# A change to a kernel

A Trainium2 kernel in Tile. Each change is traced through the code before it is run; then its result is given, and at the end why.

## The inputs

From the reference program:

~~~python
kernel_name = 'mk_hybrid_d1_jaxref_r8_484a71'
~~~

The reference program's inputs, by name, type and shape:

~~~text
L0_attn_a_x: float32 [4, 256, 512]
L0_attn_a_w_attn: float32 [1536, 512]
L0_attn_a_w_proj: float32 [512, 512]
L0_attn_a_adapter_wte: float32 [10, 512]
L0_attn_a_gating: float32 [1]
L0_attn_b_in_proj_w: float32 [18560, 512]
L0_attn_b_conv_w: float32 [10240, 1, 4]
L0_attn_b_conv_b: float32 [10240]
L0_attn_b_dt_bias: float32 [128]
L0_attn_b_A_log: float32 [128]
L0_attn_b_D: float32 [128]
L0_attn_b_norm_w: float32 [8192]
L0_attn_b_out_w: float32 [512, 8192]
L0_ffn_weight: float32 [512, 512]
L0_ffn_bias: float32 [512]
L0_ffn_centroids: float32 [64, 512]
L0_ffn_assignments: int32 [512]
~~~

## The kernel

This version passes the check below. Parts that the changes do not touch are left out, as marked.

~~~python
from contextlib import ExitStack
import numpy as np
import concourse.bass as bass
import concourse.tile as tile
from concourse import mybir
from concourse._compat import with_exitstack
F32 = mybir.dt.float32
F32R = mybir.dt.float32r
BF16 = mybir.dt.bfloat16
I32 = mybir.dt.int32
U32 = mybir.dt.uint32
AF = mybir.ActivationFunctionType
ALU = mybir.AluOpType
AX = mybir.AxisListType
PSUM = bass.MemoryType.PSUM
DRAM = bass.MemoryType.DRAM
P = 128
B, L, C = 4, 256, 512
NT = B * L
TT = NT // P
KC = C // P
NH, HD = 32, 16
NA = 10
H, PD, N, G = 128, 64, 128, 8
INTER = H * PD
NB = INTER // P
GB = NB // G
NCL = 64
FH = (NCL + C) // 2
EPS = 1e-5
# ... lines 31 to 43 stand in the diff
        c[: v.shape[0], COLS[name][0] : COLS[name][1]] = v
    r = np.arange(P)
    put("ident", np.eye(P, dtype=np.float32))
    upper = (r[None, :] >= r[:, None]).astype(np.float32)
    put("tri", np.concatenate([upper, np.ones((P, P), np.float32), upper], 1))
    put("neg", np.where(r[None, :] > r[:, None], -1e30, 0.0).astype(np.float32))
    theta = (
        np.float32(1.0)
        / np.float32(10000.0) ** (np.arange(0, HD, 2, dtype=np.float32) / np.float32(HD))
    ).astype(np.float32)
    angle = np.outer(np.arange(L, dtype=np.float32), theta).astype(np.float32)
# ... lines 55 to 60 left out
    put("idx", r[:, None].astype(np.float32))
    return c
@with_exitstack
def hybrid_kernel(
    ctx: ExitStack,
    tc: tile.TileContext,
    x_in, cst, wq, wk, wv, wte, wproj, gating,
    win, wdt, wout, nw, cw, cb, dskip, dtb, alog,
    ffw, ffb, asg, out,
):
    nc = tc.nc
    load = nc.sync.dma_start
    keep = ctx.enter_context(tc.tile_pool(name="keep", bufs=1))
    dram = ctx.enter_context(tc.tile_pool(name="dram", bufs=1, space=DRAM))
# ... lines 75 to 81 stand in the diff
    nc.vector.memset(ones, 1.0)
    stat = ctx.enter_context(tc.tile_pool(name="stat", bufs=4))
# ... lines 84 to 96 stand in the diff
            self.rstd = keep.tile([P, TT], F32, name=f"{name}rs")
        def stats(self, t):
            st = stat.tile([P, 6], F32, name="st", tag="st")
            nc.vector.bn_stats(st, x[:, t, :])
            nc.vector.bn_aggr(self.mv[:, t, :], st)
        def root(self, a, b):
            r = self.rstd[:, a:b]
            nc.scalar.activation(r, self.mv[:, a:b, 1], AF.Sqrt, bias=eps)
            nc.vector.reciprocal(r, r)
        def turned(self, t, xn, tr, xs):
            nc.vector.tensor_scalar(
                xn, x[:, t, :], self.mv[:, t, 0:1], self.rstd[:, t : t + 1],
                ALU.subtract, ALU.mult,
            )
            for k in range(KC):
                nc.tensor.transpose(tr[:, k, :], xn[:, k * P : (k + 1) * P], ident)
            split(xs, tr)
    class Feed:
        def __init__(self, name, w1, p2):
# ... lines 116 to 120 left out
            idx = t("i", [NCL, 1])
# ... lines 122 to 134 left out
        def tile(self, t, xs, halves):
            p2 = self.p2
            pa, pb = halves
            for j, o in enumerate(halves):
                mm3(o, [[v[:, k, :] for v in xs] for k in range(KC)],
                    [[v[:, k, j, :] for v in self.w] for k in range(KC)])
            small = lambda n, w: p2.tile([P, w], F32, name=f"{self.name}{n}", tag=f"f{n}")
            nm = small("nm", 1)
            nc.vector.tensor_reduce(nm, pa[:, :NCL], AX.X, ALU.max, negate=True)
            nc.vector.tensor_scalar(nm, nm, 10.0, None, ALU.mult)
            e, se = small("e", NCL), small("se", 1)
            nc.scalar.activation(e, pa[:, :NCL], AF.Exp, bias=nm, scale=10.0, accum_out=se)
            nc.vector.reciprocal(se, se)
            hit, sel = small("hit", NCL), small("sel", 1)
            nc.vector.tensor_scalar(hit, e, se, 0.01, ALU.mult, ALU.is_gt)
            nc.vector.tensor_reduce(sel, hit, AX.X, ALU.max)
            nc.vector.tensor_tensor(self.hits, self.hits, hit, ALU.max)
            new = self.new[:, t, :]
            m = FH - NCL
            nc.vector.tensor_tensor(new[:, :m], pa[:, NCL:], self.bias[:, :m], ALU.add)
            nc.vector.tensor_tensor(new[:, m:], pb, self.bias[:, m:], ALU.add)
            nc.vector.scalar_tensor_tensor(new, new, sel, x[:, t, :], ALU.mult, ALU.add)
        def select(self, cnt, rows):
            nc.tensor.matmul(cnt, self.hits, ones, start=True, stop=True)
            csel = self.p2.tile([NCL, P], BF16, name=f"{self.name}c", tag="fc")
            nc.vector.tensor_scalar(csel, cnt, 0.5, None, ALU.is_gt)
            nc.tensor.matmul(rows, csel, self.onehot, start=True, stop=True)
# ... lines 162 to 169 stand in the diff
            p2 = pool("a2", 2)
            p3 = pool("a3", 3)
            ps = pool("a_m", 2, space=PSUM)
# ... lines 173 to 179 stand in the diff
            negb = w1.tile([P, P], BF16, name="negb")
            gate_s = w1.tile([P, 1], F32, name="gate_s")
            wp_s = [w1.tile([P, KC, C], F32R, name=f"wp{j}") for j in range(2)]
            norm = Norm("a")
            def weights(w, src, tag):
                for k in range(0, KC, 2):
                    r = p2.tile([P, 2, C], F32, name="ar", tag=tag)
                    load(r, src[:, k : k + 2, :])
                    for j in range(2):
                        split([v[:, k + j, :] for v in w], r[:, j, :])
            def normed(norm, t):
                xn = p1.tile([P, C], F32, name="axn", tag="axn")
                tr = ps.tile([P, KC, P], F32, name="tr", tag="m")
                xs = [p2.tile([P, KC, P], F32R, name=f"axs{j}", tag=f"axs{j}") for j in range(2)]
                norm.turned(t, xn, tr, xs)
                return xs
            def projected(xs, w):
                pq = ps.tile([P, C], F32, name="pq", tag="m")
                mm3(pq, [[v[:, k, :] for v in xs] for k in range(KC)],
                    [[v[:, k, :] for v in w] for k in range(KC)])
                return pq
            def rotated(pq, c, f, name):
                pv = pq.rearrange("p (h d) -> p h d", h=NH)
# ... lines 203 to 209 stand in the diff
                nc.vector.tensor_tensor(t2[:, :, :hd], pv[:, :, hd:], sin[:, :, :hd], ALU.mult)
                nc.vector.tensor_tensor(t2[:, :, hd:], pv[:, :, :hd], sin[:, :, hd:], ALU.mult)
                r = p2.tile([P, NH, HD], F32, name=name, tag=name)
                nc.gpsimd.tensor_tensor(r, t1, t2, ALU.add)
                return r
            NS = 3
            stacks = [[w1.tile([P, 8, 4, HD], F32R, name=f"st{f}{i}") for i in range(NS)] for f in range(2)]
# ... lines 217 to 220 left out
            HI = (slice(0, 2), slice(0, 3, 2))
            LO = (2, 1)
            def stacked(src, f, n=P):
# ... lines 224 to 226 left out
                nc.scalar.copy(st[:n, :, HI[f], :], v.to_broadcast([n, 8, 2, HD]))
                nc.gpsimd.tensor_tensor(
                    st[:n, :, LO[f], :], src, st[:n, :, 0, :].bitcast(F32), ALU.subtract
                )
                return st.rearrange("p h s d -> p (h s d)").bitcast(F32)
            wte_s = p1.tile([P, KC, 80], F32, name="wte_s", tag="t2")
            wt = [p1.tile([P, KC, 80], F32R, name=f"wt{j}") for j in range(2)]
            akbd = w1.tile([P, 4, 4, 2 * NA], F32R, name="akbd")
            def adapter_weights():
# ... lines 236 to 242 stand in the diff
                    pk[:20].rearrange("p (b e d) -> p b e d", e=2, d=HD), bdk, ALU.mult,
                )
                for q in range(4):
                    s = stacked(ak[:20, q * 8 : q * 8 + 8, :], 1, 20)
                    tr = ps.tile([P, 4, 2 * NA], F32, name="tra", tag="m")
                    for j in range(4):
                        nc.tensor.transpose(tr[:, j, :], s[:20, j * P : (j + 1) * P], ident[:20, :20])
                    nc.scalar.copy(akbd[:, q], tr)
            avbd = w1.tile([80, 4, P], F32, name="avbd")
            def adapter_values():
                pv = ps.tile([80, C], F32, name="pv", tag="m")
                mm3(pv, [[v[:, k, :] for v in wt] for k in range(KC)],
                    [[v[:, k, :] for v in wv_s] for k in range(KC)])
                nc.vector.tensor_tensor(
                    avbd,
                    pv.rearrange("p (s c) -> p s c", s=4),
                    col("bdv")[:80].unsqueeze(1).to_broadcast([80, 4, P]),
                    ALU.mult,
                )
            vs = [w1.tile([P, 2, C + HD], F32, name=f"av{i}") for i in range(2)]
            for v in vs:
# ... lines 264 to 276 stand in the diff
                for f in range(2):
                    o = p2.tile([P, 4, L], F32R, name=f"pc{f}", tag=f"pc{f}")
                    for c in range(2):
                        s = stacked(qk[b, c, f][:, q * 8 : q * 8 + 8, :], f)
                        tr = ps.tile([P, 4, P], F32, name="trp", tag="m")
                        for j in range(4):
                            nc.tensor.transpose(tr[:, j, :], s[:, j * P : (j + 1) * P], ident)
                        cs = slice(c * P, (c + 1) * P)
# ... lines 285 to 296 stand in the diff
            def begin(b):
                state[b] = {
                    "as": p2.tile([P, 2, NH, NA], F32, name="as"),
                    "rs": p2.tile([P, 2, NH], F32, name="rs"),
                    "y": p1.tile([P, 2, C], F32, name="y"),
                    "ya": p1.tile([P, 2, C], F32, name="ya"),
                    "yT": [p1.tile([P, KC, L], F32R, name=f"yT{j}") for j in range(2)],
                }
            def scores(b, u):
                qT, kT = turned_[b, u // 2]
                rs = state[b]["rs"]
                es_ = [p2.tile([P, 4, (c + 1) * P], F32, name=f"e{c}", tag=f"e{c}") for c in range(2)]
                for c in range(2):
                    n = (c + 1) * P
                    for pr in range(2):
                        rows = slice(64 * pr, 64 * pr + 64)
                        sc = ps_s.tile([P, 2, L], F32, name="sc", tag="sc")
# ... lines 314 to 331 left out
            def turn(es_):
                e0, e1 = (
                    p2.tile([P, 4, (2 - c) * P], F32, name=f"eT{c}", tag=f"eT{c}") for c in range(2)
# ... lines 335 to 343 left out
            def weigh(b, u, eT):
                v = vs[b % 2]
                py = ps_y.tile([P, L], F32, name="py", tag="py")
# ... lines 347 to 361 left out
            def gathered(b, u, ys):
                tr = ps.tile([P, 2, 4, 32], F32, name="try", tag="m")
                for c in range(2):
                    nc.tensor.transpose(
                        tr[:, c].rearrange("p h d -> p (h d)"), ys[:, c * P : (c + 1) * P], ident
                    )
                st = state[b]
                ry = p2.tile([P, 2, 4], F32, name="ry")
                nc.vector.reciprocal(ry, st["rs"][:, :, 4 * u : 4 * u + 4])
                nc.vector.tensor_tensor(
                    st["y"][:, :, 64 * u : 64 * u + 64].rearrange("p c (h d) -> p c h d", h=4),
                    tr[:, :, :, :HD], ry.unsqueeze(3).to_broadcast([P, 2, 4, HD]), ALU.mult,
                )
            def adapted(b):
                st = state[b]
                sc = st["as"].rearrange("p c h a -> p (c h) a")
                wide = lambda v: v.unsqueeze(2).to_broadcast([P, 2 * NH, NA])
                nm = p1.tile([P, 2 * NH], F32, name="anm")
                nc.vector.tensor_reduce(nm, sc, AX.X, ALU.max, negate=True)
                nc.gpsimd.tensor_tensor(sc, sc, wide(nm), ALU.add)
                yield
                nc.scalar.activation(sc, sc, AF.Exp, scale=float(4.0 / np.sqrt(np.float32(C))))
                sa = p1.tile([P, 2 * NH], F32, name="asum")
                nc.vector.tensor_reduce(sa, sc, AX.X, ALU.add)
                nc.vector.reciprocal(sa, sa)
                nc.vector.tensor_scalar(sa, sa, gate_s, None, ALU.mult)
                nc.gpsimd.tensor_tensor(sc, sc, wide(sa), ALU.mult)
                yield
                for c in range(2):
                    pt = ps.tile([80, 4, P], F32, name="pt", tag="m")
                    for s in range(4):
                        h = c * NH + s * 8
                        nc.tensor.transpose(
                            pt[:, s, :], sc[:, h : h + 8, :].rearrange("p h a -> p (h a)"), ident
                        )
                    paT = p1.tile([80, 4, P], F32, name="paT")
                    nc.scalar.copy(paT, pt)
                    pa = ps.tile([P, C], F32, name="pya", tag="m")
# ... lines 400 to 406 left out
            def closed(b, k):
                st = state[b]
                y = st["y"][:, :, k * P : (k + 1) * P]
                nc.vector.tensor_tensor(y, y, st["ya"][:, :, k * P : (k + 1) * P], ALU.add)
                tr = ps.tile([P, L], F32, name="try2", tag="m")
                for c in range(2):
                    nc.tensor.transpose(tr[:, c * P : (c + 1) * P], y[:, c, :], ident)
                split([v[:, k, :] for v in st["yT"]], tr)
            def ended(b):
                st = state.pop(b)
                for c in range(2):
                    po = ps.tile([P, C], F32, name="po", tag="m")
                    cs = slice(c * P, (c + 1) * P)
                    mm3(po, [[v[:, k, cs] for v in st["yT"]] for k in range(KC)],
                        [[v[:, k, :] for v in wp_s] for k in range(KC)])
                    t = 2 * b + c
                    nc.vector.tensor_tensor(x[:, t, :], x[:, t, :], po, ALU.add)
# ... lines 424 to 430 stand in the diff
            load(con, cst[:, :NCOL_KEEP])
            wpool = inner.enter_context(tc.tile_pool(name="a_p", bufs=1))
            wq_s, wk_s, wv_s = (
                [wpool.tile([P, KC, C], F32R, name=f"{v}{j}") for j in range(2)] for v in ("wq", "wk", "wv")
            )
            for t in range(2):
# ... lines 437 to 460 stand in the diff
            for i in range(n + 3):
                if i < n:
                    b, u = divmod(i, 8)
# ... lines 464 to 474 stand in the diff
                    b, u = divmod(i - 2, 8)
                    yss[i - 2] = weigh(b, u, eTs.pop(i - 2))
                if 3 <= i:
                    b, u = divmod(i - 3, 8)
                    gathered(b, u, yss.pop(i - 3))
                    if u == 6:
                        for k in range(3):
                            closed(b, k)
                    if u == 7:
                        closed(b, 3)
                        ended(b)
                        if feed is not None:
                            for t in (2 * b, 2 * b + 1):
                                feed.norm.stats(t)
                            feed.norm.root(2 * b, 2 * b + 2)
                            slow += [fed(feed, t) for t in (2 * b, 2 * b + 1)]
                if i < n and i % 2 == 0 and (i // 2) % 4 < 3:
                    b, u = divmod(i, 8)
# ... lines 493 to 500 stand in the diff
                    slow += [fed(feed, t) for t in range(4)]
                for j in list(jobs):
                    if next(j, 0) == 0:
                        jobs.remove(j)
                for _ in range(2):
                    if slow and next(slow[0], 0) == 0:
                        slow.pop(0)
# ... lines 508 to 529 stand in the diff
            def fetch(i):
                if i < NW and i not in raws:
                    raws[i] = pw.tile([P, KC, P], F32, name="wr", tag="wr", bufs=3)
                    load(raws[i], win[i])
            def prepare(i):
                for n in range(i, i + 3):
                    fetch(n)
                if i < NW and i not in pieces:
                    pieces[i] = [pw.tile([P, KC, P], F32R, name=f"w{j}", tag=f"w{j}") for j in range(2)]
                    split(pieces[i], raws.pop(i))
            def project(w):
                pp = ps_p.tile([P, NT], F32, name="pp", tag="pp")
                for half in range(2):
                    cols = slice(half * 512, half * 512 + 512)
                    mm3(pp[:, cols], [[v[:, k, :] for v in w] for k in range(KC)],
                        [[v[:, k, cols] for v in xs] for k in range(KC)])
                return pp
            wdt_s = pw.tile([P, KC, P], F32, name="wdt_s", tag="wr", bufs=3)
# ... lines 548 to 553 stand in the diff
            load(a_s, alog)
            nc.scalar.activation(a_s, a_s, AF.Exp)
            prepare(0)
            prepare(1)
            cw_s = w1.tile([P, NB + 2 * G, 4], F32, name="cw_s")
            load(cw_s, cw)
            cb_s = w1.tile([P, NB + 2 * G], F32, name="cb_s")
            load(cb_s, cb)
            nw_s = w0.tile([P, NB], F32, name="nw_s")
# ... lines 563 to 574 stand in the diff
            pp = project(wd)
            reset = p2.tile([P, NT], F32, name="reset", tag="sq")[:, :512]
            nc.gpsimd.memset(reset, 1.0)
            nc.gpsimd.memset(reset.rearrange("p (c i) -> p c i", i=P)[:, :, 0:1], 0.0)
            for half in range(2):
                hs = slice(half * 512, half * 512 + 512)
                qs = slice(half * 4, half * 4 + 4)
                bs = slice(half * 2, half * 2 + 2)
                dtile = lambda n, j: po_.tile([P, 512], F32, name=n, tag=f"wo{j}", bufs=GB)
# ... lines 584 to 586 left out
                nc.vector.scalar_tensor_tensor(e, v, -1.0, v, ALU.mult, ALU.min)
# ... lines 588 to 606 left out
                first = cum.rearrange("p (b c i) -> p b c i", b=2, c=2)[:, :, 0, :]
# ... lines 608 to 610 left out
                tr = ps.tile([P, 4, P], F32, name="trd", tag="m")
                for q in range(4):
                    nc.tensor.transpose(tr[:, q, :], cum[:, q * P : (q + 1) * P], ident)
                nc.scalar.copy(
                    col_t[:, :, bs, 0:2].rearrange("p h b c -> p b c h"),
                    tr.rearrange("p (b c) h -> p b c h", b=2),
                )
                tr = ps.tile([P, 2, P], F32, name="trs", tag="m")
                for q in range(2):
                    nc.tensor.transpose(tr[:, q, :], suf[:, q, :], ident)
                nc.scalar.copy(col_t[:, :, bs, 2].rearrange("p h b -> p b h"), tr)
                tr = ps.tile([P, 4, P], F32, name="trd", tag="m")
                for q in range(4):
# ... lines 624 to 630 stand in the diff
                av = acc.rearrange("p (b t) -> p b t", b=B)
                pv = pp.rearrange("p (b t) -> p b t", b=B)
                for tap in range(3):
                    d = 3 - tap
                    nc.vector.scalar_tensor_tensor(
                        av[:, :, d:], pv[:, :, : L - d], cw_s[:, ch, tap : tap + 1], av[:, :, d:],
                        ALU.mult, ALU.add,
                    )
                nc.scalar.activation(acc, acc, AF.Silu)
                return acc
            def scores(bt, ct):
                gm = p2.tile([P, B, 3, P], F32, name="gm", tag="gm")
                for b in range(B):
# ... lines 644 to 657 left out
            def differences(h, r):
# ... lines 659 to 666 left out
                nc.vector.tensor_tensor(
                    e[:, :, 1, :], rv[:, :, 1, :],
                    col_t[:, h, :, 2:3].to_broadcast([P, B, P]), ALU.subtract,
# ... lines 670 to 672 left out
            def weighted(e, gm):
                nc.vector.tensor_tensor(e, e, gm, ALU.mult)
            def turned(n, x2):
                xd = p2.tile([P, TT, P], F32, name="xd", tag="xd", bufs=1)
                for half in range(2):
                    hs = slice(half * 4, half * 4 + 4)
                    tr = ps.tile([P, 4, P], F32, name="trx", tag="m")
                    for q in range(4):
                        c = half * 4 + q
# ... lines 682 to 688 stand in the diff
                return xd
            def product(xd, es2):
                py = ps_y.tile([P, B, L], F32, name="pyy", tag="pyy")
                for b in range(B):
                    for k in range(2):
                        for hh in range(2):
                            d = slice(hh * PD, (hh + 1) * PD)
                            nc.tensor.matmul(
                                py[d, b, k * P :], xd[:, 2 * b + k, d],
                                es2[hh][:, b, 2 * k : 2 if k == 0 else 3, :].rearrange("p s i -> p (s i)"),
                                start=(k == 0), stop=(k == 1),
# ... lines 700 to 719 stand in the diff
                load(r, wout[g * GB + k])
                n = g * GB + k
                w = [po_.tile([P, C], F32R, name=f"wo{j}", tag=f"wo{j}", bufs=GB) for j in range(2)]
                nc.scalar.activation(w[0], r, AF.Copy, scale=nw_s[:, n : n + 1])
                nc.vector.scalar_tensor_tensor(
                    w[1], r, nw_s[:, n : n + 1], w[0].bitcast(F32), ALU.mult, ALU.subtract
                )
                return w
            def root(sq):
                pq = ps.tile([P, TT], F32, name="pqs", tag="m")
                for t in range(TT):
                    nc.tensor.matmul(
                        pq[:, t : t + 1], sq[:, t * P : (t + 1) * P], ones[:, 0:1], start=True, stop=True
                    )
                rg = po_.tile([P, TT], F32, name="rg", tag="rg")
# ... lines 735 to 755 stand in the diff
                order += [("x", n), ("g", n)]
                if n % GB == 6 and n // GB + 1 < G:
                    order.append(("b", n // GB + 1))
                if n % GB == 7 and n // GB + 1 < G:
                    order.append(("c", n // GB + 1))
            at = {v: i for i, v in enumerate(order)}
            def projected(kind, n):
                i = at[kind, n]
                prepare(i + 1)
                prepare(i + 2)
                return project(pieces.pop(i))
            bt = conv(projected("b", 0), NB, "gb", 3)
            ct = conv(projected("c", 0), NB + G, "gb", 3)
            gms = {0: scores(bt, ct)}
            rr = {h: rows(h) for h in range(2)}
            stage, sqs, wos, rgs, todo = {}, {}, {}, {}, []
            recalled = []
            PER = {1: 2, 2: 2, 3: 2, 4: 1, 5: 1}
            for i in range(NB + 1):
                g, gi = divmod(i, GB)
                if i < NB:
                    x2 = conv(projected("x", i), i, "x2", 2)
                if 1 <= i <= NB:
                    m = i - 1
                    px2, gt, xd, em = stage.pop(m)
                    py = product(xd, em)
                    sq = sqs.get(m // GB)
                    sqs[m // GB] = gated(m, px2, gt, py, sq)
                if i < NB:
                    pp = projected("g", i)
                    gt = p2.tile([P, NT], F32, name="gt", tag="gt", bufs=1)
                    nc.scalar.activation(gt, pp, AF.Silu)
                    em = []
                    for h in (2 * i, 2 * i + 1):
                        em.append(differences(h, rr.pop(h)))
# ... lines 791 to 802 stand in the diff
                        bt = conv(projected("b", g + 1), NB + g + 1, "gb", 3)
                    if gi == 7 and g + 1 < G:
                        ct = conv(projected("c", g + 1), NB + G + g + 1, "gb", 3)
                        gms[g + 1] = scores(bt, ct)
# ... lines 807 to 850 stand in the diff
        return np.ascontiguousarray(w.T.reshape(-1, P, w.shape[0]).transpose(1, 0, 2))
    wa = f["attn_a_w_attn"]
    wte = np.tile(f["attn_a_adapter_wte"], (8, 1))
    wi = f["attn_b_in_proj_w"]
    order = [2 * NB, 2 * NB + G]
    for n in range(NB):
        order += [NB + n, n]
        g, gi = divmod(n, GB)
        if g + 1 < G and gi == 6:
            order.append(2 * NB + g + 1)
        if g + 1 < G and gi == 7:
            order.append(2 * NB + G + g + 1)
    blocks = wi[: (2 * NB + 2 * G) * P].reshape(-1, P, KC, P)[order]
# ... lines 864 to 889 left out
def kernel(**inputs):
# ... lines 891 to 894 left out
    for name, a in arrange(inputs).items():
        arrays[f"in_{name}_dram"] = a
        args.append(
            nc.dram_tensor(
# ... lines 899 to 901 left out
    args.append(nc.dram_tensor("out_0_dram", (NT, C), F32, kind="ExternalOutput").ap())
# ... lines 903 to 906 left out
~~~

## The check

Each version is built for the chip and then run in the instruction-level simulator with its race detector on. The run must end, and the outputs must be finite and agree with the reference within bounds. A version can fail by a data race, a semaphore race, a deadlock, NaN or inf, wrong values, a read of memory that it has not written, or a refusal by the build. The simulator fills memory that was never written with NaN and refuses most reads of bytes that still belong to an earlier tile. Tile gives a tile its slot at its first write; tiles of one tag take their slots in the order in which the code first writes them, while other ready work may be reordered; a deadlock over slots is found when the kernel is built. The race detector takes semaphore waits and drains, with what follows from them, as order. Queue order serves between TensorE's matmuls and transposes, except in the row-tile case below; on another engine it does not order a compute instruction's write after an earlier compute instruction's read, whatever the distance. It also counts as data races, when nothing orders them, two engines on one PSUM bank and 32-partition quadrant, reads included; two matmuls from different row tiles of one tiling mode into one bank and quadrant; and two Pool instructions in which different Q7 cores both read or both write the same 16 partitions, the cores being counted from each operand's start partition. A wait on an engine's compute instruction covers its earlier compute instructions. Most reads of SBUF or PSUM bytes last written under another tensor's name are refused, padding included.

## Change 1, to the kernel above

~~~diff
--- before.py
+++ after.py
@@ -31,13 +31,13 @@
 COLS = {}
 _at = 0
 for _name, _w in (
-    ("ident", 128), ("tri", 384), ("neg", 128), ("rot", 128),
-    ("bdk", 2), ("bdv", 128), ("idx", 1),
+    ("ident", 128), ("neg", 128), ("rot", 128), ("bdk", 2), ("bdv", 128), ("idx", 1), ("tri", 384),
 ):
     COLS[_name] = (_at, _at + _w)
     _at += _w
 NCOL = _at
-NCOL_KEEP = COLS["tri"][1]
+NCOL_KEEP = COLS["ident"][1]
+NCOL_ATTN = COLS["bdv"][1]
 def constants():
     c = np.zeros((P, NCOL), np.float32)
     def put(name, v):
@@ -75,7 +75,6 @@
     x = keep.tile([P, TT, C], F32, name="x")
     con = keep.tile([P, NCOL_KEEP], F32, name="con")
     ident = con[:, : COLS["ident"][1]]
-    tri = con[:, COLS["tri"][0] : COLS["tri"][1]]
     eps = keep.tile([P, 1], F32, name="eps")
     nc.vector.memset(eps, EPS)
     ones = keep.tile([P, P], F32, name="ones")
@@ -84,13 +83,13 @@
     def split(hl, v):
         nc.scalar.copy(hl[0], v)
         nc.vector.tensor_tensor(hl[1], v, hl[0].bitcast(F32), ALU.subtract)
-    def mm3(o, ls, rs):
+    def mm3(o, ls, rs, first=True, last=True):
         n = len(ls)
         for k in range(n):
             (lh, ll), (rh, rl) = ls[k], rs[k]
-            nc.tensor.matmul(o, lh, rh, start=(k == 0), stop=False)
+            nc.tensor.matmul(o, lh, rh, start=(first and k == 0), stop=False)
             nc.tensor.matmul(o, lh, rl, start=False, stop=False)
-            nc.tensor.matmul(o, ll, rh, start=False, stop=(k == n - 1))
+            nc.tensor.matmul(o, ll, rh, start=False, stop=(last and k == n - 1))
     class Norm:
         def __init__(self, name):
             self.mv = keep.tile([P, TT, 2], F32, name=f"{name}mv")
@@ -162,8 +161,9 @@
             self.mask = rows.bitcast(U32)
         def take(self, t):
             nc.vector.copy_predicated(x[:, t, :], self.mask, self.new[:, t, :])
-    def attention():
-        with ExitStack() as es, ExitStack() as inner:
+    def attention(later):
+        with ExitStack() as es:
+            inner = ExitStack()
             pool = lambda name, bufs, **kw: es.enter_context(tc.tile_pool(name=name, bufs=bufs, **kw))
             w1 = pool("a_w", 1)
             p1 = pool("a1", 1)
@@ -173,7 +173,7 @@
             ps_s = pool("a_s", 3, space=PSUM)
             ps_t = pool("a_t", 2, space=PSUM)
             ps_y = pool("a_y", 1, space=PSUM)
-            acon = w1.tile([P, NCOL - NCOL_KEEP], F32, name="acon")
+            acon = w1.tile([P, NCOL_ATTN - NCOL_KEEP], F32, name="acon")
             col = lambda name: acon[:, COLS[name][0] - NCOL_KEEP : COLS[name][1] - NCOL_KEEP]
             rot = col("rot").rearrange("p (c f s d) -> p c f s d", c=2, f=2, s=2)
             identb = w1.tile([P, P], BF16, name="identb")
@@ -203,7 +203,7 @@
                 cos, sin = (
                     rot[:, c, f, s, :].unsqueeze(1).to_broadcast([P, NH, HD]) for s in range(2)
                 )
-                t1 = p1.tile([P, NH, HD], F32, name="t1", tag="t1")
+                t1 = p2.tile([P, NH, HD], F32, name="t1", tag="t1")
                 nc.vector.tensor_tensor(t1, pv, cos, ALU.mult)
                 t2 = p1.tile([P, NH, HD], F32, name="t2", tag="t2")
                 hd = HD // 2
@@ -236,7 +236,7 @@
                 pk = ps.tile([80, C], F32, name="pk", tag="m")
                 mm3(pk, [[v[:, k, :] for v in wt] for k in range(KC)],
                     [[v[:, k, :] for v in wk_s] for k in range(KC)])
-                ak = p1.tile([80, NH, HD], F32, name="ak", tag="t1")
+                ak = p2.tile([80, NH, HD], F32, name="ak", tag="t1")
                 bdk = col("bdk")[:20].unsqueeze(1).unsqueeze(3).to_broadcast([20, NH // 2, 2, HD])
                 nc.vector.tensor_tensor(
                     ak[:20].rearrange("p (b e) d -> p b e d", e=2),
@@ -264,13 +264,15 @@
                 nc.gpsimd.memset(v[:, :, C:], 0.0)
             qk, turned_ = {}, {}
             def prepared(b):
+                xs = []
                 for c in range(2):
-                    xs = normed(norm, 2 * b + c)
+                    xs.append(normed(norm, 2 * b + c))
                     yield
                     for f, w in ((0, wq_s), (1, wk_s)):
-                        qk[b, c, f] = rotated(projected(xs, w), c, f, f"r{f}{c}")
+                        qk[b, c, f] = rotated(projected(xs[c], w), c, f, f"r{f}{c}")
                         yield
-                    nc.scalar.copy(vs[b % 2][:, c, :C], projected(xs, wv_s))
+                for c in range(2):
+                    nc.scalar.copy(vs[b % 2][:, c, :C], projected(xs[c], wv_s))
                     yield
             def pieces(b, q):
                 out = []
@@ -285,12 +287,13 @@
                         nc.scalar.copy(o[:, :, cs], tr) if f else nc.vector.tensor_copy(o[:, :, cs], tr)
                     out.append(o)
                 turned_[b, q] = out
+            def adapter_scores(b, q):
                 pa = ps.tile([P, 2, 8, NA], F32, name="pa", tag="m")
                 for c in range(2):
                     for j in range(4):
                         nc.tensor.matmul(
                             pa[:, c, 2 * j : 2 * j + 2, :].rearrange("p h a -> p (h a)"),
-                            out[0][:, j, c * P : (c + 1) * P], akbd[:, q, j, :], start=True, stop=True,
+                            turned_[b, q][0][:, j, c * P : (c + 1) * P], akbd[:, q, j, :], start=True, stop=True,
                         )
                 nc.scalar.copy(state[b]["as"][:, :, q * 8 : q * 8 + 8, :], pa)
             state = {}
@@ -424,7 +427,8 @@
             def fed(f, t):
                 xs = normed(f.norm, t)
                 yield
-                f.tile(t, xs, [ps.tile([P, FH], F32, name="pd", tag="m") for _ in range(2)])
+                where = (ps, "m") if t < 6 else (ps_s, "sc")
+                f.tile(t, xs, [where[0].tile([P, FH], F32, name="pd", tag=where[1]) for _ in range(2)])
                 yield
             xv = x_in.rearrange("(t p) c -> p t c", p=P)
             load(x[:, 0:2, :], xv[:, 0:2, :])
@@ -437,24 +441,28 @@
                 norm.stats(t)
             norm.root(0, 2)
             weights(wq_s, wq, "pc0")
-            load(acon, cst[:, NCOL_KEEP:])
+            load(acon, cst[:, NCOL_KEEP:NCOL_ATTN])
             weights(wk_s, wk, "pc1")
             weights(wv_s, wv, "pc0")
             load(x[:, 2:TT, :], xv[:, 2:TT, :])
             load(gate_s, gating.to_broadcast([P, 1]))
             load(wte_s, wte)
+            nc.gpsimd.tensor_copy(identb, ident)
+            nc.gpsimd.tensor_copy(negb, col("neg"))
+            for _ in prepared(0):
+                pass
             for t in range(2, TT):
                 norm.stats(t)
             norm.root(2, TT)
-            nc.vector.tensor_copy(identb, ident)
-            nc.vector.tensor_copy(negb, col("neg"))
-            for _ in prepared(0):
-                pass
-            split(wt, wte_s)
-            adapter_weights()
-            adapter_values()
             weights(wp_s, wproj, "pc1")
             jobs, slow = [], []
+            def adapter():
+                split(wt, wte_s)
+                adapter_weights()
+                adapter_scores(0, 0)
+                yield
+                adapter_values()
+                yield
             n = B * 8
             es_, eTs, yss = {}, {}, {}
             feed = None
@@ -464,11 +472,15 @@
                     if u == 0:
                         begin(b)
                         pieces(b, 0)
+                        if i == 0:
+                            jobs.append(adapter())
                         if b + 1 < B:
                             jobs.append(prepared(b + 1))
                     if u == 5:
                         jobs.append(adapted(b))
                     es_[i] = scores(b, u)
+                    if u % 2 == 0 and i > 0:
+                        adapter_scores(b, u // 2)
                 if 1 <= i <= n:
                     eTs[i - 1] = turn(es_.pop(i - 1))
                 if 2 <= i <= n + 1:
@@ -493,8 +505,10 @@
                     pieces(b, u // 2 + 1)
                 if i == n - 8:
                     inner.close()
-                    feed = Feed("f", inner.enter_context(tc.tile_pool(name="f1", bufs=1)),
-                                inner.enter_context(tc.tile_pool(name="f2", bufs=2)))
+                    feed = Feed("f", *(
+                        later.enter_context(tc.tile_pool(name=f"f{v}", bufs=v, side="right", reuse_waits="tile"))
+                        for v in (1, 2)
+                    ))
                     for t in range(4):
                         feed.norm.stats(t)
                     feed.norm.root(0, 4)
@@ -508,22 +522,20 @@
             for j in slow:
                 for _ in j:
                     pass
-            feed.select(ps.tile([NCL, P], F32, name="cnt", tag="m"), ps_y.tile([P, C], F32, name="msk", tag="py"))
-            for t in range(TT):
-                feed.take(t)
-                mnorm.stats(t)
-    def mixer():
+            return feed
+    def mixer(feed, later):
         with ExitStack() as es, ExitStack() as inner:
             pool = lambda name, bufs, **kw: es.enter_context(tc.tile_pool(name=name, bufs=bufs, **kw))
             inside = lambda name, bufs, **kw: inner.enter_context(tc.tile_pool(name=name, bufs=bufs, **kw))
-            w0 = pool("m0", 1)
-            po_ = pool("mo", 2)
-            ps = pool("m_m", 2, space=PSUM)
-            w1 = inside("m1", 1)
-            pw = inside("mw", 3)
-            p2 = inside("m2", 2)
-            ps_p = inside("m_p", 2, space=PSUM)
-            ps_y = inside("m_y", 1, space=PSUM)
+            freed = {"reuse_waits": "tile"}
+            w0 = pool("m0", 1, **freed)
+            po_ = pool("mo", 2, **freed)
+            ps = pool("m_m", 2, space=PSUM, **freed)
+            w1 = inside("m1", 1, **freed)
+            pw = inside("mw", 3, **freed)
+            es_y, es_p = ExitStack(), ExitStack()
+            ps_y = es_y.enter_context(tc.tile_pool(name="m_y", bufs=1, space=PSUM, side="right", **freed))
+            ps_p = es_p.enter_context(tc.tile_pool(name="m_p", bufs=2, space=PSUM, **freed))
             NW = win.shape[0]
             raws, pieces = {}, {}
             xs = [w1.tile([P, KC, NT], F32R, name=f"mx{i}") for i in range(2)]
@@ -548,6 +560,8 @@
             load(wdt_s, wdt)
             wd = [pw.tile([P, KC, P], F32R, name=f"wd{i}", tag=f"w{i}") for i in range(2)]
             split(wd, wdt_s)
+            tri = w1.tile([P, 3 * P], F32, name="tri")
+            load(tri, cst[:, COLS["tri"][0] : COLS["tri"][1]])
             dtb_s = w1.tile([P, 1], F32, name="dtb_s")
             load(dtb_s, dtb)
             a_s = w1.tile([P, 1], F32, name="a_s")
@@ -563,12 +577,23 @@
             load(nw_s, nw)
             dh = w1.tile([P, NB], F32, name="dh")
             load(dh, dskip)
+            mnorm = Norm("m")
+            feed.select(
+                ps.tile([NCL, P], F32, name="cnt", tag="m"),
+                ps_y.tile([P, B * L], F32, name="msk", tag="pyy")[:, :C],
+            )
             for half in range(2):
+                ts = range(half * 4, half * 4 + 4)
+                for t in ts:
+                    feed.take(t)
+                    mnorm.stats(t)
                 mnorm.root(half * 4, half * 4 + 4)
-                for t in range(half * 4, half * 4 + 4):
+                for t in ts:
                     xn = po_.tile([P, C], F32, name="mxn", tag="wor", bufs=2)
                     tr = ps.tile([P, KC, P], F32, name="tr", tag="m")
                     mnorm.turned(t, xn, tr, [v[:, :, t * P : (t + 1) * P] for v in xs])
+            later.close()
+            p2 = inside("m2", 2, **freed)
             cumd = dram.tile([H, NT], F32, name="cumd")
             col_t = w1.tile([P, H, B, 3], F32, name="col_t")
             dt_t = w1.tile([P, TT, H], F32, name="dt_t")
@@ -624,7 +649,7 @@
                     nc.tensor.transpose(tr[:, q, :], dt[:, q * P : (q + 1) * P], ident)
                 nc.scalar.copy(dt_t[:, qs, :], tr)
             def conv(pp, ch, tag, bufs):
-                acc = p2.tile([P, NT], F32, name="acc", tag=tag, bufs=bufs)
+                acc = (po_ if tag == "gb" else p2).tile([P, NT], F32, name="acc", tag=tag, bufs=bufs)
                 nc.scalar.activation(
                     acc, pp, AF.Identity, bias=cb_s[:, ch : ch + 1], scale=cw_s[:, ch, 3:4]
                 )
@@ -682,7 +707,7 @@
                         nc.tensor.transpose(tr[:, q, :], x2[:, c * P : (c + 1) * P], ident)
                     nc.scalar.copy(xd[:, hs, :], tr)
                 xv = xd.rearrange("p c (h d) -> p c h d", h=2)
-                nc.gpsimd.tensor_tensor(
+                (nc.gpsimd if n < NB - 1 else nc.vector).tensor_tensor(
                     xv, xv, dt_t[:, :, 2 * n : 2 * n + 2].unsqueeze(3).to_broadcast([P, TT, 2, PD]),
                     ALU.mult,
                 )
@@ -700,20 +725,24 @@
                             )
                 return py
             def gated(n, x2, gt, py, sq):
-                gb = p2.tile([P, NT], F32, name="gb", tag="gb", bufs=3)
+                gb = po_.tile([P, NT], F32, name="gb", tag="gb", bufs=3)
                 nc.vector.scalar_tensor_tensor(
                     gb, x2, dh[:, n : n + 1], py.rearrange("p b t -> p (b t)"), ALU.mult, ALU.add
                 )
                 nc.vector.tensor_tensor(gb, gb, gt, ALU.mult)
-                load(spill[(n // GB) % 2][n % GB], gb)
+                if n < NB - 1:
+                    load(spill[(n // GB) % 2][n % GB], gb)
+                else:
+                    last.append(gb)
                 if sq is None:
                     sq = p2.tile([P, NT], F32, name="sq", tag="sq")
                     nc.scalar.activation(sq, gb, AF.Square)
                 else:
                     s1 = p2.tile([P, NT], F32, name="s1", tag="s1", bufs=1)
                     nc.scalar.activation(s1, gb, AF.Square)
-                    nc.gpsimd.tensor_tensor(sq, sq, s1, ALU.add)
+                    (nc.gpsimd if n < NB - 1 else nc.vector).tensor_tensor(sq, sq, s1, ALU.add)
                 return sq
+            last = []
             spill = [dram.tile([GB, P, NT], F32, name=f"spill{i}") for i in range(2)]
             def out_weights(g, k):
                 r = po_.tile([P, C], F32, name="wor", tag="wor", bufs=2)
@@ -735,21 +764,23 @@
                 nc.scalar.activation(rg, pq, AF.Sqrt, bias=eps, scale=1.0 / (GB * P))
                 nc.vector.reciprocal(rg, rg)
                 return rg
-            def recall(g, t):
-                hl = []
-                for half in range(2):
-                    r = po_.tile([P, 4, P], F32, name="gr", tag="gr", bufs=2)
-                    load(r, spill[g % 2][half * 4 : half * 4 + 4, :, t * P : (t + 1) * P].rearrange("k p t -> p k t"))
-                    s = [po_.tile([P, 4, P], F32R, name=f"gh{j}", tag=f"gh{j}", bufs=3) for j in range(2)]
-                    split(s, r)
-                    hl.append(s)
-                return hl
-            def finish(t, hl, ws, rg):
-                po = ps.tile([P, C], F32, name="pog", tag="m")
-                mm3(po, [[v[:, k % 4, :] for v in hl[k // 4]] for k in range(GB)],
-                    [[v for v in ws[k]] for k in range(GB)])
+            def recall(g, t, half):
+                r = po_.tile([P, 4, P], F32, name="gr", tag="gr", bufs=2)
+                s = [po_.tile([P, 4, P], F32R, name=f"gh{j}", tag=f"gh{j}", bufs=3) for j in range(2)]
+                ts = slice(t * P, (t + 1) * P)
+                n = 3 if half == 1 and g == G - 1 else 4
+                load(r[:, :n, :], spill[g % 2][half * 4 : half * 4 + n, :, ts].rearrange("k p t -> p k t"))
+                split([v[:, :n, :] for v in s], r[:, :n, :])
+                if n < 4:
+                    split([v[:, n, :] for v in s], last[0][:, ts])
+                return s
+            def partial(po, g, hl, half):
+                ks = range(half * 4, half * 4 + 4)
+                mm3(po, [[v[:, k % 4, :] for v in hl] for k in ks], [wos[g][k] for k in ks],
+                    half == 0, half == 1)
+            def scaled(g, t, po):
                 nc.vector.scalar_tensor_tensor(
-                    x[:, t, :], po, rg[:, t : t + 1], x[:, t, :], ALU.mult, ALU.add
+                    x[:, t, :], po, rgs[g][:, t : t + 1], x[:, t, :], ALU.mult, ALU.add
                 )
             order = [("b", 0), ("c", 0)]
             for n in range(NB):
@@ -791,12 +822,16 @@
                         if h + 2 < H:
                             rr[h + 2] = rows(h + 2)
                 if gi == 0 and i >= GB:
+                    todo = [(g - 1, t) for t in range(TT)]
+                if gi == 1 and i >= GB:
                     rgs[g - 1] = root(sqs.pop(g - 1))
-                    todo = [(g - 1, t) for t in range(TT)]
                 for _ in range(PER.get(gi, 0)):
                     if recalled:
                         q, t, hl = recalled.pop(0)
-                        finish(t, hl, wos[q], rgs[q])
+                        po = ps.tile([P, C], F32, name="pog", tag="m")
+                        for half in range(2):
+                            partial(po, q, hl[half], half)
+                        scaled(q, t, po)
                 if i < NB:
                     xd = turned(i, x2)
                     if gi == 6 and g + 1 < G:
@@ -807,44 +842,52 @@
                     for e in em:
                         weighted(e, gms[g])
                     stage[i] = (x2, gt, xd, em)
-                for _ in range(PER.get(gi + 1, 0)):
+                for _ in range(PER.get(gi + 1, 0) if i < NB else 0):
                     if todo:
                         q, t = todo.pop(0)
-                        recalled.append((q, t, recall(q, t)))
+                        recalled.append((q, t, [recall(q, t, half) for half in range(2)]))
                 if gi >= 5 and g < G:
                     ks = {5: (0, 1, 2), 6: (3, 4, 5), 7: (6, 7)}[gi]
                     wos.setdefault(g, []).extend(out_weights(g, k) for k in ks)
+            es_p.close()
+            ps_o = pool("m_o", 4, space=PSUM, **freed)
+            pos = {}
+            def begun(t):
+                pos[t] = ps_o.tile([P, C], F32, name="pog", tag="po")
+                partial(pos[t], G - 1, recall(G - 1, t, 0), 0)
+            for t in range(4):
+                begun(t)
+            rgs[G - 1] = root(sqs.pop(G - 1))
+            es_y.close()
             inner.close()
-            ps_f = pool("f_m", 2, space=PSUM)
-            ps_d = pool("f_d", 4, space=PSUM)
-            f1, f2 = pool("f1", 1), pool("f2", 2)
+            ps_d = pool("f_d", 2, space=PSUM, side="right", **freed)
+            f1, f2 = pool("f1", 1, **freed), pool("f2", 2, **freed)
             feed = Feed("g", f1, f2)
             ov = out.rearrange("(t p) c -> p t c", p=P)
             turned_ = {}
             def fed(t):
                 feed.tile(t, turned_.pop(t), [ps_d.tile([P, FH], F32, name="pd", tag="pd") for _ in range(2)])
             for t in range(TT):
-                while todo and len(recalled) < 2:
-                    q, tt = todo.pop(0)
-                    recalled.append((q, tt, recall(q, tt)))
-                q, tt, hl = recalled.pop(0)
-                finish(tt, hl, wos[q], rgs[q])
+                po = pos.pop(t)
+                partial(po, G - 1, recall(G - 1, t, 1), 1)
+                scaled(G - 1, t, po)
+                if t + 4 < TT:
+                    begun(t + 4)
                 feed.norm.stats(t)
                 feed.norm.root(t, t + 1)
                 if t:
                     fed(t - 1)
                 xn = f2.tile([P, C], F32, name="gxn", tag="gxn")
-                tr = ps_f.tile([P, KC, P], F32, name="tr", tag="tr")
+                tr = ps.tile([P, KC, P], F32, name="tr", tag="m")
                 turned_[t] = [f2.tile([P, KC, P], F32R, name=f"gxs{j}", tag=f"gxs{j}") for j in range(2)]
                 feed.norm.turned(t, xn, tr, turned_[t])
             fed(TT - 1)
-            feed.select(ps_f.tile([NCL, P], F32, name="cnt", tag="tr"), ps_f.tile([P, C], F32, name="msk", tag="tr"))
+            feed.select(ps.tile([NCL, P], F32, name="cnt", tag="m"), ps.tile([P, C], F32, name="msk", tag="m"))
             for t in range(TT):
                 feed.take(t)
                 load(ov[:, t, :], x[:, t, :])
-    mnorm = Norm("m")
-    attention()
-    mixer()
+    later = ExitStack()
+    mixer(attention(later), later)
 def arrange(inputs):
     f = {k[3:]: np.asarray(v) for k, v in inputs.items()}
     def turned(w):
~~~

### Trace

1. The hunks, in order:
   - Constants: `ident` 0:128, `neg` 128:256, `rot` 256:384, `bdk` 384:386, `bdv` 386:514, `idx` 514:515, `tri` 515:899. `NCOL_KEEP` = 128, `NCOL_ATTN` = 514.
   - `tri` leaves `con`; `mm3` gains `first`/`last`.
   - `attention(later)`: `inner` becomes a plain stack, `acon` shrinks to 386 columns, and tag `t1` moves from `p1` to `p2`.
   - `prepared` holds two `xs` and does the V projections last. `adapter_scores` is split out of `pieces`.
   - `fed` takes its `pd` tiles from tag `sc` for t >= 6.
   - Prologue: adapter work becomes a job, and the bf16 copies go to Pool.
   - Main loop: `adapter_scores(b, u // 2)` comes after `scores` at even u. Feed pools go to the right side.
   - Mixer: pool sides, `tri` load, select/take inside, `p2` opened late, `gb` in `po_`, last `gb` kept in SBUF, `recall` by half, `partial`/`scaled`, and four output banks.

2. Constants. `acon` takes `cst[:, 128:514]`, and `col("bdv")` is acon 258:386, the last 128 of its 386 columns. `neg`, `rot` and `bdk` also lie inside. `idx` is outside `acon`, and Feed "g" has no `acon` in scope. Feed's own load of `idx` is left out. `tri` has its own tile of 384 columns, loaded before the mixer's first `scores`. The printed uses close.

3. `mm3` in halves. `partial(po, g, hl, 0)` passes True, False: start on its first matmul and no stop. Half 1 passes False, True, so it has no start. Each `po` is [128, 512] fp32, one full bank. The Trainium skill's PSUM page says `first_mm` clears the bits of its own bank only, so four open groups in four banks do not disturb one another. Closed.

4. PSUM totals. Attention has 2+3+2+1 = 8 banks. The mixer has `m_m` 2, `m_y` one 4 KiB tile = 2, and `m_p` two 4 KiB tiles = 4, again 8. After `es_p.close()`, `m_o` takes those 4. After `es_y.close()`, `f_d` takes 2 on the right. The total stays 8 and each side closes top first.

5. `prepared` with two `xs`. Tags `axs0`/`axs1` have two slots, both held until the V projections. Could another `normed` come between and need a third? `prepared(3)` is appended at i = 16 and yields 2 x 3 + 2 = 8 times, at i = 16 to 23. Feed starts at i = 24. No `fed` overlaps it, and the weights in `a_p` are no longer used when `inner.close()` runs. The i = 24 call only ends the generator.

6. `wte_s` shares tag `t2` (one slot) with the rotations. Its reader `split(wt, wte_s)` now stands after `prepared(0)` and `pieces(0, 0)`. Does this block for ever? The split needs only the load of `wte_s` and the separate tiles `wt`. It is ready work and may be moved ahead of the blocked `t2` write. No cycle is formed.

7. `as`, the adapter scores, needs its writers counted. Before the change, each `pieces(b, q)` ended with `nc.scalar.copy(state[b]["as"][:, :, q * 8 : q * 8 + 8, :], pa)`. `pieces(b, 0)` ran at u = 0, and `pieces(b, u // 2 + 1)` at u = 0, 2, 4 gave q = 1, 2, 3. All 32 heads were written by the end of the u = 4 trip.
   After the change the writer is `if u % 2 == 0 and i > 0: adapter_scores(b, u // 2)`. For b = 0, q = 0 comes from the `adapter()` job at i = 0, q = 1 at i = 2, q = 2 at i = 4, and q = 3 at i = 6. For b = 1: i = 8, 10, 12, 14.

8. The reader is `if u == 5: jobs.append(adapted(b))`, which is unchanged. Does the job start late enough? `for j in list(jobs): if next(j, 0) == 0` runs at the bottom of the same trip, so its first step is traced at i = 5. That step has no yield in front. It takes `sc = st["as"].rearrange("p c h a -> p (c h) a")`, all 64 (c, h) rows, then `nc.vector.tensor_reduce(nm, sc, AX.X, ALU.max, negate=True)`. Heads 24 to 31 of both c are read, and their scores come only from `adapter_scores(0, 3)`, traced at i = 6.

9. Could reordering or another writer save it? Tile derives dependencies from the traced order. The i = 6 copy overwrites bytes that the i = 5 reduce reads, so it is ordered after that reduce. `begin` only creates the tile, `p2.tile([P, 2, NH, NA], F32, name="as")`, with no memset. For b = 0 the missing bytes are 2 x 8 x 10 floats per partition with no write under that tile. The next line, `nc.gpsimd.tensor_tensor(sc, sc, wide(nm), ALU.add)`, reads them as well.

10. Does the value matter? At i = 6 the raw scores overwrite heads 24 to 31, and the exponential is then taken without the shift. Softmax does not depend on the shift, so the final numbers might even agree. The read of unwritten bytes at i = 5 remains, on every schedule, and yields NaN in `nm` if it is let through.

11. `select` in the mixer. `cnt` and `msk` use `ps` and `ps_y` after attention's pools close, while `later` keeps Feed's tiles until `later.close()`, which is after all eight `take` calls. The mask stays in the `pyy` slot until the first `product`. Closed.

12. The last group. `n = 3` for half 1 of g = 7 reads three spilled blocks. The fourth comes from `last[0]`, `gb` of n = 63, in `po_`, which outlives `inner`. `split` writes slices 0:3 and 3, so all four `k` are written. Closed.

13. SBUF space: `gb` and `tri` only move between pools. Feed's right-hand pools now sit beside `m0`, `mo`, `m1` and `mw`, but Feed's tiles are partly left out and the sum cannot be formed.

14. Ranking. The certain fault is the early read of `as` at i = 5, ahead of anything in the mixer. The space question in step 13 stays open but shows no failure. The forecast is a read of memory never written. NaN on the way is the neighbouring label for the same event.

Verdict before the run: it reads memory that it has not written, or goes out of bounds (chance of passing: 5 in 100).

### Result

The version read memory that it had not written, or went out of bounds.

~~~text
RuntimeError: Attempt to read data for sbuf tensor as_345 (id: 71) accessed memory that's partially uninitialized
~~~

## Trying a fix

Steps 7 to 9 found this. The message's `as_345` is the `as` tile from `begin(0)`. At i = 5 `adapted(0)` reduces all four groups of eight heads, but `adapter_scores(0, 3)` is traced only at i = 6. Group 3 must be written before the jobs of trip 5 run.

~~~diff
--- before.py
+++ after.py
@@ -480,6 +480,6 @@
                         jobs.append(adapted(b))
                     es_[i] = scores(b, u)
-                    if u % 2 == 0 and i > 0:
-                        adapter_scores(b, u // 2)
+                    if u in (0, 2, 4, 5) and i > 0:
+                        adapter_scores(b, (u + 1) // 2)
                 if 1 <= i <= n:
                     eTs[i - 1] = turn(es_.pop(i - 1))
~~~

The calls give q = 0, 1, 2, 3 at u = 0, 2, 4, 5. `pieces(b, 3)` stands in trip u = 4, so its operand exists, and `adapted` keeps its start ahead of `closed`. No tile or bank is added; group 3's matmuls merely come one trip earlier. The adapter job still supplies q = 0 for b = 0. The main risk is a later fault in the mixer or its pools, which the stopped run could hide. Chance of passing: 82 in 100.

The patched version passed the check.

The run confirms that with q = 3 copied at u = 5 all of `as` is written before `adapted` reads it; the patched version was not run on a chip. The patch cures the fault and keeps the split. It gives up only the even-trip pattern: group 3 is scored one trip sooner. "Group 3 must be written before the jobs of trip 5 run" holds only while `if u == 5:` stays. No single hunk was tested alone.

## Why change 1 failed

The deciding rule is the check's refusal of unwritten reads, together with the traced order from which Tile derives its dependencies: a write traced after a read cannot supply it. Before the change, the trip u = 4 protected these lines, because `pieces(b, u // 2 + 1)` copied q = 3 there.

On a chip (not run), the raw scores of heads 24 to 31 would arrive after the shift and before the exponential, so those heads lose only their max subtraction. The printed code does not show whether the exponential could then overflow, so harm is unclear.

The trace in hindsight. Steps 7 to 9 decided it, and the recount agrees with them. The first result shows that the build finished, which settles the slot question of step 6 and the space doubt of step 13 for that version; the passing run of the patched version covers them again. Steps 2 and 13 rested partly on left-out Feed lines. The trace named no second fault, and the passing run showed none.

To carry over. When a producer is split out of a helper and called on a later trip, list for each trip which slices are written, and compare with the trip on which the unchanged consumer job first reads the whole tile. Within one trip, the write must also stand ahead of the read in the traced order, as `adapter_scores` at u = 5 stands above the loop over `jobs`.
